# A change to a kernel

A Trainium2 kernel in raw Bass. Each change is traced through the code before it is run; then its result is given, and at the end why.

## The inputs

The reference program's inputs, by name, type and shape:

~~~text
x: float32 [8, 256, 1024]
itok_B_0_2: int32 [8]
itok_B_0_23: int32 [8]
L0_cond_W: float32 [1024, 1024]
L0_cond_lora_A: float32 [5, 1024, 32]
L0_cond_lora_B_w: float32 [1024, 32]
L1_cond_W: float32 [1024, 1024]
L1_cond_b: float32 [1024]
L1_cond_lora_As: float32 [32, 1024, 16]
L1_cond_lora_Bs: float32 [32, 16, 1024]
~~~

## The kernel

This version passes the check below. Parts that the changes do not touch are left out, as marked.

~~~python
from contextlib import ExitStack
import concourse.bass as bass
from concourse import mybir
ACT = mybir.ActivationFunctionType
ALU = mybir.AluOpType
BF16 = mybir.dt.bfloat16
F32 = mybir.dt.float32
F32R = mybir.dt.float32r
B, T, D, RA, RB, NL, NS = 8, 256, 1024, 32, 16, 5, 32
S0, S1 = 0.5, 2.0
K = D // 128
H = K // 2
U = RA + RB
NWARM = 7
class Order:
    def __init__(self, names):
        self.names = list(names)
        self.at = {n: i + 1 for i, n in enumerate(self.names)}
        assert len(self.at) == len(self.names)
PIECES = [(0, 256), (256, 512)]
def loads():
    out = []
    for k in range(H):
        out += [("B21", k, 0)] + [("A12", k, p) for p in range(2 if k == 0 else 1)]
    for k in range(H):
        out += [("B11", k, 0), ("A11", k, 0)]
    out.append(("B0", 0, 0))
    for k in range(H):
        out += [(q, k, 0) for q in ("A21", "A22", "B12", "B22")]
    return out
def lora_kernel(nc, xT, w0, w1T, la, lb, las, lbs, bias, i0, i1, out):
    def batch_steps(b):
        if b == 0:
            return ["P1", "P5", "P6", "P2a", "P7", "P2", "P3", "D", "P4", "U"]
        if b + 1 < B:
            return ["P1", "P5", "P6", "P2", "P7", "D", "U", "P3", "P4"]
        return ["P1", "P5", "P6", "P2a", "P7", "P2", "D", "P3", "P4"]
    pe_names = (
        [("m2", i) for i in range(H)] + [("m1", i) for i in range(H)] + [("GT", 0), ("T",), ("BP", 0)]
        + [(p, i) for p in ("m6", "m5", "m7") for i in range(H)] + [("GTa",), ("BP", 1), ("GT", 1)]
# ... lines 41 to 44 left out
        pe_names += [(n, b + 1) if n == "U" else (n, b) for n in batch_steps(b) if n != "P2a"]
    pe_at = Order(pe_names).at
    one = lambda q, ks=range(H): [(q, k, k + 1) for k in ks]
    two = lambda q, ks=(0, 2): [(q, k, k + 2) for k in ks]
    h = lambda l: [("H",) + t for t in l]
    l_ = lambda l: [("L",) + t for t in l]
    act_prog, dve_prog = [("TAB",)], [("WM",)]
# ... lines 52 to 89 left out
    dve_prog += l_(two("M11")) + [("TML",), ("B1L",)] + [("M22", i) for i in range(H)] + l_(two("S4") + two("T4"))
    act_prog += h([("M22", 0, 2)]) + [("BT", 1)] + h([("M22", 2, 4)]) + [("GTS", 1)] + [("BQ", 1, q) for q in (1, 2, 3)]
    dve_prog += l_([("M22", 0, 2)]) + [("BR", 1)] + l_([("M22", 2, 4)]) + [("RG", g, c) for c in range(2) for g in range(2)]
    act_prog += [("xH", 0, 0)] + [("GR", j) for j in range(2)] + [("xH", 0, 1), ("aH", 0), ("gH", 0), ("RH", 0)]
    dve_prog += [("xL", 0, 0), ("M12", 0), ("xL", 0, 1), ("SA", 0, 1), ("aL", 0), ("SA", 0, 3), ("gL", 0)]
    for i in range(H):
        dve_prog += ([("M12", i)] if i > 0 else []) + ([("SA", 0, 2)] if i == 0 else [("SA", 0, 4)] if i == 1 else l_([("V1", i - 2, i - 1)]))
        dve_prog += [("V1", i), ("V3", i)] + ([("RL", 0)] if i == 1 else [])
# ... lines 98 to 100 left out
    dve_prog += l_([("V1", 2, 3)]) + [("SL", 0, 1)] + l_([("V1", 3, 4), ("V3", 0, 2)]) + [("SL", 0, 2)] + l_(two("V2"))
    act_prog += [("SH", 0, 3), ("SH", 0, 4), ("E1", 0)] + h([("M21", 3, 4)]) + [("UH", 0), ("E2", 0)]
    dve_prog += l_([("V3", 2, 4)]) + [("SL", 0, 3), ("SL", 0, 4)] + l_(one("M21")) + [("V4", i) for i in range(H)]
    dve_prog += [("U2", 0), ("UT", 0), ("UL", 0)] + l_([("V4", 0, 2)])
    act_prog += h(two("V4")) + [("xH", 1, 0), ("E3", 0), ("aH", 1), ("gH", 1), ("xH", 1, 1)]
    dve_prog += [("C22a", 0)] + l_([("V4", 2, 4)]) + [("xL", 1, 0), ("xL", 1, 1), ("C11", 0), ("aL", 1), ("gL", 1), ("C22b", 0)]
    act_prog += [("SH", 1, n) for n in range(1, 5)] + [("E4", 0), ("UH", 1), ("E1", 1), ("RH", 1)]
    dve_prog += [("SL", 1, n) for n in range(1, 5)] + [("C12", 0), ("U2", 1), ("UT", 1), ("UL", 1), ("RL", 1)]
    for b in range(1, B):
        more = b + 1 < B
        act_prog += [("E1", b)] if b > 1 else []
        if more:
            act_prog += [("aH", b + 1), ("gH", b + 1), ("xH", b + 1, 0), ("E2", b), ("xH", b + 1, 1)]
            dve_prog += [("aL", b + 1), ("gL", b + 1), ("xL", b + 1, 0), ("C11", b), ("xL", b + 1, 1)]
        else:
            act_prog.append(("E2", b))
        act_prog.append(("E3", b))
        dve_prog += [("C22a", b), ("C22b", b)]
        if not more:
            dve_prog.append(("C11", b))
        if more:
            act_prog += [("UH", b + 1)] + [("SH", b + 1, n) for n in range(1, 5)]
            dve_prog += [("U2", b + 1), ("UT", b + 1), ("UL", b + 1)] + [("SL", b + 1, n) for n in range(1, 4)]
        act_prog.append(("E4", b))
        dve_prog.append(("C12", b))
        if more:
            act_prog.append(("RH", b + 1))
            dve_prog += [("SL", b + 1, 4), ("RL", b + 1)]
    act_at, dve_at = Order(act_prog).at, Order(dve_prog).at
    H_at = {(n[1], k): v for n, v in act_at.items() if n[0] == "H" for k in range(n[2], n[3])}
    L_at = {(n[1], k): v for n, v in dve_at.items() if n[0] == "L" for k in range(n[2], n[3])}
    H_at["A12", 0], L_at["A12", 0] = act_at["HP", 1], dve_at["LP", 1]
    XBANK, ZBANK, YBANK, DBANK, UBANK = (5, 1), 6, 7, 0, 4
    ctx = ExitStack()
    with ctx:
        sem = lambda n: ctx.enter_context(nc.semaphore(n))
        base = -(-nc.sbuf_base // 64) * 64
        arena = ctx.enter_context(nc.sbuf_tensor("arena", [128, (nc.sbuf_usable_end - base) // 4 - 16], F32))
        def at(name, shape, dt, offset):
            return nc.alloc_sbuf_tensor_at(name, [128] + shape, dt, offset=base + offset)
        oR = {q: 8192 * n for n, q in enumerate(("A11", "B12", "A21", "A22", "B11", "B22", "A12", "B21"))}
# ... lines 142 to 145 left out
        oQ = 65536 + 6 * 16384
# ... lines 147 to 149 left out
        SH = at("SH", [4, 2, H, 128], F32R, oS["e"])
        zo = [at(f"zo{n}", [512], F32, oR["A21"] + 2048 * i) for i, n in enumerate(("11", "12", "22", "21"))]
        Rg = at("Rg", [2, D], F32, oR["B11"])
        G = at("G", [K, B * RB], F32, oR["B22"])
        R = at("R", [D], F32R, oR["B22"] + 4096)
        ones = at("ones", [T], F32, oR["B22"] + 4096)
# ... lines 156 to 163 left out
        W = at("W", [K, 96], F32R, oQ + 32768)
# ... lines 165 to 169 left out
        THL = at("THL", [2, B, RA], F32R, oQ + 44032)
# ... lines 171 to 174 left out
        Bt = at("Bt", [512], F32, oQ + 46080)
        ident = at("ident", [128], F32, oQ + 48128)
        mask = at("mask", [B], F32, oQ + 48640)
        xraw = at("xraw", [K, T], F32, oQ + 8192)
        X1 = at("X1", [2, H, T], F32R, oQ + 16384)
        X2 = [at("X20", [2, H, T], F32R, oQ + 24576), at("X21", [2, H, T], F32R, oQ)]
        slot = at("slot", [K, 176], F32R, oQ + 32768)
        STA = [at(f"STA{i}", [T], F32R, oQ + 38400 + 2048 * i) for i in range(2)]
        STB = [at(f"STB{i}", [T], F32R, oQ + 39424 + 2048 * i) for i in range(2)]
        Rraw = at("Rraw", [D], F32, oQ + 42496)
        rawA0 = at("rawA0", [K, RA], F32, oQ + 46592)
        tmp = at("tmp", [T], F32, oQ + 47616)
        HOME = {"A12": "b", "B21": "d", "A11": "a", "B11": "c", "S2": "e", "T2": "f", "S3": "a", "T3": "f", "S1": "c",
                "A22": "d", "B22": "e", "T1": "b", "S4": "a", "T4": "b", "M22": "c", "V1": "f", "V2": "b", "V3": "a",
                "V4": "d"}
        FROM = {"S3": "A11", "T3": "B12", "S1": "A21", "T1": "B11", "S4": "A12", "T4": "B21", "M22": "A22", "V3": "A21",
                "V4": "A22"}
        def home(q):
            return {"M11": MM11, "M21": MM21}[q] if q in ("M11", "M21") else slots[HOME[q]]
        def source(q, lo, hi):
            if q in ("S2", "V1"):
                return low["e" if q == "S2" else "f"][:, lo:hi, :]
            if q == "T2":
                return low["f"][:, lo:hi, :]
            if q in ("M11", "V2"):
                return M11[:, lo:hi, :]
            if q == "M21":
                return bank[lo][:, :].unsqueeze(1)
            return raw[FROM.get(q, q)][:, lo:hi, :]
        bank = [ctx.enter_context(nc.psum_tensor(f"bank{i}", [128, 512], F32)) for i in range(8)]
        s_pe, s_act, s_dve = sem("s_pe"), sem("s_act"), sem("s_dve")
        s_pool = sem("s_pool")
        d_w = {l: sem("d_{}_{}_{}".format(*l)) for l in loads()}
        d_A1, d_B1, d_bias, d_one = sem("d_las"), sem("d_lbs"), sem("d_bias"), sem("d_one")
        d_x, d_a0, d_R, d_Rv = sem("d_x"), sem("d_a0"), sem("d_R"), sem("d_Rv")
        d_z = [sem(f"d_z{i}") for i in range(4)]
        d_sum = {(n, k): sem(f"d_{n}_{k}") for n in ("I_A22", "I_B22") for k in range(2, H)}
        d_sum |= {(n, k): sem(f"d_{n}_{k}") for n in ("S1", "U2P5", "V2") for k in range(H)}
        pool_prog = ["id0", "ident", "mk0", "mk1", "mask", "wz"]
        pool_prog += ["slot", "Rraw", "ones", "v0"]
        pool_prog += [("SA", b, n) for b in range(1, B) for n in (1, 3, 2, 4)]
        pool_at = Order([n for n in pool_prog if n != "v0"]).at
        def x_quarters():
            return (xraw[:, k:k + H, c:c + 128] for c in (0, 128) for k in (0, H))
        block = ctx.enter_context(nc.Block())
        @block.gpsimd
        def _(eng):
            eng.memset(ident[:, :], 0.0).then_inc(s_pool, 1)
            eng.wait_ge(s_pool, pool_at["id0"])
            eng.affine_select(out=ident[:, :], in_=ident[:, :], compare_op=ALU.not_equal, fill=1.0, base=0,
                              pattern=[[-1, 128]], channel_multiplier=1).then_inc(s_pool, 1)
            eng.memset(mask[:, :], S0).then_inc(s_pool, 1)
            eng.wait_ge(s_pool, pool_at["mk0"])
            eng.affine_select(out=mask[:, :], in_=mask[:, :], compare_op=ALU.is_ge, fill=0.0, base=0,
                              pattern=[[-RB, B]], channel_multiplier=1).then_inc(s_pool, 1)
            eng.wait_ge(s_pool, pool_at["mk1"])
            eng.affine_select(out=mask[:, :], in_=mask[:, :], compare_op=ALU.is_ge, fill=0.0, base=RB - 1,
                              pattern=[[RB, B]], channel_multiplier=-1).then_inc(s_pool, 1)
            eng.memset(Ws[:, :, 0:RA].bitcast(F32), 0.0)
            eng.memset(W[:, :, 0:RA].bitcast(F32), 0.0).then_inc(s_pool, 1)
            ia1 = nc.values_load_multi_w_load_instructions(
                i1[0:1, 0:B], engines=(mybir.EngineType.Pool,), min_val=0, max_val=NS - 1)[1]
            for b in range(B):
                eng.dma_start(rawA1[:, b, :, :], las[bass.ds(ia1[b], 1), :, :, :].rearrange(
                    "o p k r -> p (o k) r")).then_inc(d_A1, 16)
            def add(name, k, o, i):
                eng.dma_start(o, i, accum_op=ALU.add).then_inc(d_sum[name, k], 16)
            for k in range(H):
                if k > 1:
# ... lines 244 to 248 left out
                add("S1", k, raw["A21"][:, k, :], raw["A22"][:, k, :])
            eng.wait_ge(s_dve, L_at["T1", H - 1])
            for b in range(B):
                eng.dma_start(rawB1[RB * b:RB * (b + 1), :], lbs[bass.ds(ia1[b], 1), :, :].rearrange(
                    "o r n -> (o r) n")).then_inc(d_B1, 16)
            def load_v(b):
                if b >= 1:
                    eng.wait_ge(s_dve, dve_at["RL", b - 1])
                else:
                    eng.wait_ge(s_pool, pool_at["Rraw"])
                for o in (0, 64):
                    eng.dma_start(Rraw[o + 32:o + 48, :], lbs[bass.ds(ia1[b], 1), :, :].rearrange(
                        "o r n -> (o r) n")).then_inc(d_Rv, 16)
            tt = eng.tensor_tensor
            for k in range(H):
                eng.wait_ge(s_act, max(act_at["U2s", k], act_at["P5s", k]))
                add("U2P5", k, raw["A21"][:, k, :], raw["A22"][:, k, :])
            xa1, xa2, xb1, xb2 = x_quarters()
            for op in pool_prog[6:]:
                if op == "slot":
                    eng.wait_ge(s_pe, pe_at["BP", 1])
                    ins = eng.memset(slot[:, :, :].bitcast(F32), 0.0)
                elif op == "Rraw":
                    eng.wait_ge(s_dve, dve_at["RG", 1, 1])
                    ins = eng.memset(Rraw[:, :], 0.0)
                elif op == "ones":
                    for i in range(2):
                        eng.memset(STA[i][:, :].bitcast(F32), 0.0)
                        eng.memset(STB[i][:, :].bitcast(F32), 0.0)
                    ins = eng.memset(ones[:, :], 1.0)
                elif op == "v0":
                    load_v(0)
                    for k in range(H):
                        eng.wait_ge(s_dve, max(dve_at["V3", k], L_at["M11", k]))
                        add("V2", k, M11[:, k, :], raw["A21"][:, k, :])
                    continue
                else:
                    _, b, n = op
                    if n == 1:
                        load_v(b)
                    if n == 1:
                        eng.wait_ge(s_dve, dve_at["xL", b, 1])
                        ins = tt(xb2, xb1, xb2, ALU.add)
                    elif n == 3:
                        eng.wait_ge(s_pool, pool_at["SA", b, 1])
                        ins = tt(xb1, xa1, xb1, ALU.subtract)
                    elif n == 2:
                        eng.wait_ge(s_pool, pool_at["SA", b, 3])
                        ins = tt(xa1, xb2, xa1, ALU.subtract)
                    else:
# ... lines 299 to 301 left out
        def xhl(b, half, p, k, c):
            return (X1 if half == 0 else X2[b % 2])[:, p, k, c]
        def s_raw(n):
            k, c = {1: (H, 128), 2: (0, 0), 3: (0, 128), 4: (H, 0)}[n]
            return xraw[:, k:k + H, c:c + 128]
        @block.sync
        def _(eng):
            def load(q, k, p):
                if q == "B0":
                    o, i = rawB0[:, :, :], lb
                else:
                    r, c = H * (q in ("A12", "A22", "B21", "B22")), 512 * (q in ("A21", "A22", "B12", "B22"))
                    lo, hi = PIECES[p] if (q, k) == ("A12", 0) else (0, 512)
                    o = raw[q][:, k, lo:hi]
                    i = (w0 if q[0] == "A" else w1T)[128 * (r + k):128 * (r + k + 1), c + lo:c + hi]
                eng.dma_start(o, i).then_inc(d_w[q, k, p], 16)
# ... lines 318 to 321 left out
            def load_a0(b):
                if b >= 1:
                    eng.wait_ge(s_dve, dve_at["aL", b - 1])
                else:
                    eng.wait_ge(s_dve, dve_at["BR", 1])
                eng.dma_start(rawA0[:, :, :], la[bass.ds(ia0[b], 1), :, :, :].rearrange(
                    "o p k r -> p (o k) r")).then_inc(d_a0, 16)
            def load_x(b):
                if b >= 1:
                    eng.wait_ge(s_dve, dve_at["SL", b - 1, 4])
                else:
                    eng.wait_ge(s_pe, pe_at["GTa",])
                eng.dma_start(xraw[:, :, :], xT[b]).then_inc(d_x, 16)
            def load_r(b):
                g, q = divmod(b, 4)
                if b >= 1:
                    eng.wait_ge(s_dve, dve_at["RL", b - 1])
                for o in (0, 64):
                    eng.dma_start(Rraw[o:o + 32, :], Rg[32 * q:32 * q + 32, g, :]).then_inc(d_R, 16)
            def store(b, i, j, z):
                c = slice(512 * j, 512 * (j + 1))
                eng.dma_start(out[T * b + 128 * i:T * b + 128 * (i + 1), c], zo[z][:, :]).then_inc(d_z[z], 16)
            load_x(0)
            load_a0(0)
            eng.wait_ge(s_pool, pool_at["Rraw"])
            for o in (48, 112):
                eng.dma_start(Rraw[o:o + 1, :], bias).then_inc(d_bias, 16)
            load_r(0)
            eng.wait_ge(s_pool, pool_at["ones"])
            for i in range(2):
                for o in (48, 112):
                    eng.dma_start(STA[i][o:o + 1, :].bitcast(F32), ones[0:1, :]).then_inc(d_one, 16)
            load_a0(1)
            load_x(1)
            for b in range(B):
                if b + 1 < B:
                    load_r(b + 1)
                eng.wait_ge(s_dve, dve_at["C11", b])
                store(b, 0, 0, 0)
                if b + 2 < B:
                    load_a0(b + 2)
                eng.wait_ge(s_dve, dve_at["C22b", b])
                store(b, 1, 1, 2)
                eng.wait_ge(s_dve, dve_at["C12", b])
# ... lines 366 to 373 left out
        def _(eng):
            def copy(o, i, scale=1.0):
                return eng.activation(o, i, ACT.Copy, scale=scale)
            def wait_raw(q, lo, hi):
# ... lines 378 to 392 left out
                elif q == "M21":
                    eng.wait_ge(s_pe, pe_at["m4", lo])
            def wait_home(q, lo, hi):
                last = {"S3": ("GT", 0), "T1": ("GT", 0), "S1": ("BP", 0), "A22": ("BP", 0), "B22": ("m6", H - 1),
                        "T3": ("m6", H - 1), "S4": ("m7", H - 1), "T4": ("m5", H - 1), "M22": ("GTa",),
                        "V1": ("BP", 1), "V2": ("m4", H - 1), "V3": ("m3", H - 1), "V4": ("m4", H - 1)}
                if q in last:
                    eng.wait_ge(s_pe, pe_at[last[q]])
                elif q == "M11":
                    eng.wait_ge(s_dve, max(L_at["S3", k] for k in range(lo, hi)))
                elif q == "M21":
                    eng.wait_ge(s_dve, max(L_at["S4", k] for k in range(lo, hi)))
            for op in act_prog:
                k = op[0]
                if k == "TAB":
                    eng.wait_ge(s_dve, dve_at["WM",])
# ... lines 409 to 473 left out
                elif k == "GR":
                    j = op[1]
                    eng.wait_ge(s_pe, pe_at["TR", j])
                    eng.wait_ge(s_dve, L_at["B22", H - 1])
                    ins = copy(G[:, 4 * j:4 * j + 4, :].rearrange("p k n -> p (k n)"), bank[6 + j][:, :], S1)
                elif k == "RH":
                    b = op[1]
                    eng.wait_ge(d_bias, 32)
                    eng.wait_ge(d_R, 32 * (b + 1))
                    eng.wait_ge(d_Rv, 32 * (b + 1))
                    if b >= 1:
                        eng.wait_ge(s_pe, pe_at["P4", b - 1])
                    else:
                        eng.wait_ge(d_one, 64)
                    ins = copy(R[:, :], Rraw[:, :])
                elif k == "xH":
                    _, b, h = op
                    eng.wait_ge(d_x, 16 * (b + 1))
                    if b == 0:
                        eng.wait_ge(s_pe, pe_at[("TR", 1) if h else ("TB", 1, 1)])
                    elif h == 0:
                        eng.wait_ge(s_pe, pe_at["P1", b - 1])
                    elif b == 1:
                        eng.wait_ge(s_dve, dve_at["V4", H - 1])
                    else:
                        eng.wait_ge(s_pe, pe_at["P4", b - 2])
                    ins = copy(xhl(b, h, 0, slice(0, H), slice(0, T)), xraw[:, H * h:H * (h + 1), :])
                elif k == "aH":
                    b = op[1]
                    eng.wait_ge(d_a0, 16 * (b + 1))
                    if b == 0:
                        eng.wait_ge(s_pool, pool_at["slot"])
                    else:
                        eng.wait_ge(s_pe, pe_at["U", b - 1])
                    ins = copy(slot[:, :, 64:64 + RA], rawA0[:, :, :])
                elif k == "gH":
                    b = op[1]
                    if b == 0:
                        eng.wait_ge(s_act, act_at["GR", 1])
                    ins = copy(slot[:, :, 64 + RA:64 + U], G[:, :, RB * b:RB * (b + 1)])
                elif k == "SH":
                    _, b, n = op
                    if b == 0:
                        eng.wait_ge(s_dve, dve_at["SA", 0, n])
                        eng.wait_ge(s_pe, pe_at["m3", H - 1])
                    else:
                        eng.wait_ge(s_pool, pool_at["SA", b, n])
                        eng.wait_ge(s_pe, pe_at[{1: "P5", 2: "P6", 3: "P7", 4: "P3"}[n], b - 1])
                    ins = copy(SH[:, n - 1, 0, :, :], s_raw(n))
                elif k == "UH":
                    b = op[1]
                    eng.wait_ge(s_pe, pe_at["U", b])
                    if b >= 2:
                        eng.wait_ge(s_pe, pe_at["P4", b - 2])
                    else:
                        eng.wait_ge(d_one, 64)
                    ins = copy(STA[b % 2][0:U, :], bank[UBANK][0:U, 0:T])
                elif k in ("E1", "E2", "E3", "E4"):
                    b = op[1]
                    z = int(k[1]) - 1
                    eng.wait_ge(s_pe, pe_at[("P1", "P6", "P7", "P4")[z], b])
                    if b >= 1:
                        eng.wait_ge(d_z[z], 16 * b)
                    else:
                        eng.wait_ge(s_dve, L_at["V3", z])
                    ins = copy(zo[z][:, :], bank[XBANK[b % 2]][:, :])
                ins.then_inc(s_act, 1)
        @block.vector
        def _(eng):
            def rest(o, i, h):
                return eng.tensor_tensor(o, i, h.bitcast(F32), ALU.subtract)
            for op in dve_prog:
# ... lines 546 to 588 left out
                    ins = eng.tensor_tensor(raw["A12"][:, i, :], raw["A12"][:, i, :], low["e"][:, i, :], ALU.subtract)
# ... lines 590 to 609 left out
                    ins = eng.tensor_tensor(raw["B21"][:, i, :], raw["B21"][:, i, :], low["f"][:, i, :], ALU.subtract)
# ... lines 611 to 679 left out
                elif k == "RG":
                    _, g, c = op
                    eng.wait_ge(s_pe, pe_at["TB", g, c])
                    eng.wait_ge(s_act, act_at["BQ", c, 3])
                    ins = eng.tensor_tensor(Rg[:, g, 512 * c:512 * (c + 1)], bank[4 + 2 * g + c][:, :],
                                            Brep[:, 512 * c:512 * (c + 1)], ALU.add)
                elif k == "RL":
                    eng.wait_ge(s_act, act_at["RH", op[1]])
                    ins = rest(R[64:128, :], Rraw[64:128, :], R[64:128, :])
                elif k == "xL":
                    _, b, h = op
                    eng.wait_ge(s_act, act_at["xH", b, h])
                    a = slice(0, H), slice(0, T)
                    ins = rest(xhl(b, h, 1, *a), xraw[:, H * h:H * (h + 1), :], xhl(b, h, 0, *a))
                elif k == "SA":
                    n = op[2]
                    xa1, xa2, xb1, xb2 = x_quarters()
                    eng.wait_ge(s_dve, dve_at[{1: ("xL", 0, 1), 3: ("SA", 0, 1), 2: ("SA", 0, 3), 4: ("SA", 0, 2)}[n]])
                    o, i0_, i1_, f = {1: (xb2, xb1, xb2, ALU.add), 3: (xb1, xa1, xb1, ALU.subtract),
                                      2: (xa1, xb2, xa1, ALU.subtract), 4: (xa2, xa2, xa1, ALU.subtract)}[n]
# ... lines 700 to 703 left out
                    ins = rest(SH[:, n - 1, 1, :, :], s_raw(n), SH[:, n - 1, 0, :, :])
                elif k == "aL":
                    eng.wait_ge(s_act, act_at["aH", op[1]])
                    ins = rest(slot[:, :, 128:128 + RA], rawA0[:, :, :], slot[:, :, 64:64 + RA])
                elif k == "gL":
                    b = op[1]
                    eng.wait_ge(s_act, act_at["gH", b])
                    ins = rest(slot[:, :, 128 + RA:128 + U], G[:, :, RB * b:RB * (b + 1)], slot[:, :, 64 + RA:64 + U])
                elif k == "U2":
                    b = op[1]
                    eng.wait_ge(s_act, act_at["UH", b])
                    ins = eng.tensor_copy(STA[b % 2][64:64 + U, :], bank[UBANK][0:U, 0:T])
                elif k == "UT":
                    ins = rest(tmp[0:U, :], bank[UBANK][0:U, 0:T], STA[op[1] % 2][0:U, :])
                elif k == "UL":
                    b = op[1]
                    eng.wait_ge(s_dve, dve_at["UT", b])
                    ins = eng.tensor_tensor(STB[b % 2][0:U, :], bank[UBANK][64:64 + U, 0:T], tmp[0:U, :], ALU.add)
                elif k in ("C11", "C22a", "C22b", "C12"):
                    b = op[1]
                    z, bk, n = {"C11": (0, ZBANK, "P2"), "C22a": (2, YBANK, "P5"), "C22b": (2, DBANK, "D"),
                                "C12": (1, YBANK, "P3")}[k]
                    eng.wait_ge(s_pe, pe_at[n, b])
                    if k == "C22b":
                        eng.wait_ge(s_dve, dve_at["C22a", b])
                    else:
                        eng.wait_ge(s_act, act_at[("E1", "E2", "E3")[z], b])
                    ins = eng.tensor_tensor(zo[z][:, :], bank[bk][:, :], zo[z][:, :], ALU.add)
                ins.then_inc(s_dve, 1)
        @block.tensor
        def _(eng):
            mm = eng.matmul
            signals = []
            def done(ins, *name):
                signals.append(name)
                ins.then_inc(s_pe, 1)
# ... lines 740 to 743 left out
            PASSES = ((0, 0), (0, 1), (1, 0))
# ... lines 745 to 817 left out
            def second_gt(halves):
                for m0 in halves:
                    for n, (x, y) in enumerate(PASSES):
                        for m in range(m0, m0 + H):
                            w, q = (A1[:, x, m, :], slots["c"]) if m < H else (A1d[:, x, m - H, :], slots["d"])
                            ins = mm(bank[7][:, :], w, q[:, y, m % H, :], start=(n == 0 and m == 0),
                                     stop=(n == 2 and m == K - 1), skip_group_check=True)
                return ins
# ... lines 826 to 853 left out
            def transposes():
                eng.wait_ge(s_act, act_at["GTS", 1])
                for j in range(2):
                    eng.wait_ge(s_dve, dve_at["RG", 1, j])
                    for n in range(4):
                        i = 4 * j + n
                        ins = eng.transpose(bank[6 + j][:, 128 * n:128 * (n + 1)], gts[:, 128 * i:128 * (i + 1)], ident[:, :])
                    done(ins, "TR", j)
            def third(i):
                if i == 1:
                    transposes()
                eng.wait_ge(s_dve, dve_at["RG", *divmod(i, 2)])
                if i >= 2:
                    eng.wait_ge(s_act, act_at["GR", i - 2])
            by_columns("m3", third, "S4", "B22", H, True)
            by_columns("m4", lambda i: eng.wait_ge(s_dve, dve_at["M22", i]), "A22", "T4", 0, False)
            TA, TB_ = slice(0, 128), slice(128, 256)
            def low_rank(b):
                eng.wait_ge(s_dve, dve_at["xL", b, 1])
                eng.wait_ge(s_dve, dve_at["gL", b])
                if b == 0:
                    eng.wait_ge(s_dve, dve_at["M12", UBANK - H])
                else:
                    eng.wait_ge(s_dve, dve_at["UL", b - 1])
                for p in range(2):
                    for k in range(K):
                        w = slot[:, k, 64:176] if p == 0 else slot[:, k, 0:112]
                        ins = mm(bank[UBANK][0:112, 0:T], w, xhl(b, k // H, p, k % H, slice(0, T)),
                                 start=(p == 0 and k == 0), stop=(p == 1 and k == K - 1))
                done(ins, "U", b)
            def product(bk, x, m, start, lead=None, stop=True, passes=range(3)):
                for n in passes:
                    px, pm = ((1, 0), (0, 1), (0, 0))[n]
                    for k in range(H):
                        if lead is not None:
                            lead(n, k)
                        ins = mm(bk[:, :], x(px, k), m(pm, k), start=(start and n == 0 and k == 0),
                                 stop=(stop and n == 2 and k == H - 1), skip_group_check=True)
                return ins
            def delta(bk, b, tok, j, start=False):
                c = slice(512 * j, 512 * (j + 1))
                mm(bk[:, :], STB[b % 2][:, tok], R[:, c], start=start, stop=False, skip_group_check=True)
                return mm(bk[:, :], STA[b % 2][:, tok], R[:, c], start=False, stop=True, skip_group_check=True)
            low_rank(0)
            for b in range(B):
                bX, bZ, bY, bD = bank[XBANK[b % 2]], bank[ZBANK], bank[YBANK], bank[DBANK]
# ... lines 900 to 903 left out
                def made(q):
                    if b > 0:
                        return None
                    def lead(p, k):
                        if p == 0:
                            eng.wait_ge(s_act, H_at[q, k])
                        elif p == 1:
                            eng.wait_ge(s_dve, L_at[q, k])
                    return lead
                for step in batch_steps(b):
# ... lines 914 to 943 left out
                    elif step == "P7":
                        eng.wait_ge(s_act, act_at["E2", b])
                        eng.wait_ge(s_dve, dve_at["SL", b, 3])
                        ins = product(bX, s[3], m_("V3"), False, made("V3"))
                    elif step == "D":
                        if b >= 1:
                            eng.wait_ge(s_dve, dve_at["C22b", b - 1])
                        else:
                            eng.wait_ge(s_dve, dve_at["V4", DBANK])
                        ins = delta(bD, b, TB_, 1, start=True)
                    elif step == "U":
                        low_rank(b + 1)
                        continue
                    elif step == "P3":
                        eng.wait_ge(s_dve, dve_at["C22a", b])
                        eng.wait_ge(s_dve, dve_at["SL", b, 4])
                        product(bY, s[4], m_("M22"), False, made("M22"), stop=False)
                        ins = delta(bY, b, TA, 1)
                    elif step == "P4":
                        eng.wait_ge(s_act, act_at["E3", b])
                        product(bX, xb2, m_("V4"), False, made("V4"), stop=False)
                        ins = delta(bX, b, TB_, 0)
                    done(ins, step, b)
            assert signals == [tuple(n) for n in pe_names]
_INS = ["xT", "w0", "w1T", "la", "lb", "las", "lbs", "bias", "i0", "i1"]
def kernel(**inputs):
# ... lines 970 to 987 left out
    args = [nc.dram_tensor(n, arrays[n].shape, mybir.dt.from_np(arrays[n].dtype), kind="ExternalInput").ap()
            for n in _INS]
    out = nc.dram_tensor("out", (B * T, D), F32, kind="ExternalOutput").ap()
# ... lines 991 to 994 left out
~~~

## The check

Each version is built for the chip and then run in the instruction-level simulator with its race detector on. The run must end, and the outputs must be finite and agree with the reference within bounds. A version can fail by a data race, a semaphore race, a deadlock, NaN or inf, wrong values, a read of memory that it has not written, or a refusal by the build. The simulator fills memory that was never written with NaN and refuses most reads of bytes that still belong to an earlier tile.

## Change 1, to the kernel above

~~~diff
--- before.py
+++ after.py
@@ -31,10 +31,10 @@
 def lora_kernel(nc, xT, w0, w1T, la, lb, las, lbs, bias, i0, i1, out):
     def batch_steps(b):
         if b == 0:
-            return ["P1", "P5", "P6", "P2a", "P7", "P2", "P3", "D", "P4", "U"]
+            return ["P1", "P5", "P6", "P2a", "P7", "P2", "P3", "D", "R", "P4", "U"]
         if b + 1 < B:
-            return ["P1", "P5", "P6", "P2", "P7", "D", "U", "P3", "P4"]
-        return ["P1", "P5", "P6", "P2a", "P7", "P2", "D", "P3", "P4"]
+            return ["P1", "P5", "P6", "P2", "P7", "D", "U", "R", "P3", "P4"]
+        return ["P1", "P5", "P6", "P2a", "P7", "P2", "D", "R", "P3", "P4"]
     pe_names = (
         [("m2", i) for i in range(H)] + [("m1", i) for i in range(H)] + [("GT", 0), ("T",), ("BP", 0)]
         + [(p, i) for p in ("m6", "m5", "m7") for i in range(H)] + [("GTa",), ("BP", 1), ("GT", 1)]
@@ -90,8 +90,8 @@
     dve_prog += l_(two("M11")) + [("TML",), ("B1L",)] + [("M22", i) for i in range(H)] + l_(two("S4") + two("T4"))
     act_prog += h([("M22", 0, 2)]) + [("BT", 1)] + h([("M22", 2, 4)]) + [("GTS", 1)] + [("BQ", 1, q) for q in (1, 2, 3)]
     dve_prog += l_([("M22", 0, 2)]) + [("BR", 1)] + l_([("M22", 2, 4)]) + [("RG", g, c) for c in range(2) for g in range(2)]
-    act_prog += [("xH", 0, 0)] + [("GR", j) for j in range(2)] + [("xH", 0, 1), ("aH", 0), ("gH", 0), ("RH", 0)]
-    dve_prog += [("xL", 0, 0), ("M12", 0), ("xL", 0, 1), ("SA", 0, 1), ("aL", 0), ("SA", 0, 3), ("gL", 0)]
+    act_prog += [("xH", 0, 0)] + [("GR", j) for j in range(2)] + [("BH",), ("xH", 0, 1), ("aH", 0), ("gH", 0), ("RH", 0)]
+    dve_prog += [("xL", 0, 0), ("M12", 0), ("xL", 0, 1), ("SA", 0, 1), ("aL", 0), ("SA", 0, 3), ("gL", 0), ("BL",)]
     for i in range(H):
         dve_prog += ([("M12", i)] if i > 0 else []) + ([("SA", 0, 2)] if i == 0 else [("SA", 0, 4)] if i == 1 else l_([("V1", i - 2, i - 1)]))
         dve_prog += [("V1", i), ("V3", i)] + ([("RL", 0)] if i == 1 else [])
@@ -101,31 +101,35 @@
     dve_prog += l_([("V1", 2, 3)]) + [("SL", 0, 1)] + l_([("V1", 3, 4), ("V3", 0, 2)]) + [("SL", 0, 2)] + l_(two("V2"))
     act_prog += [("SH", 0, 3), ("SH", 0, 4), ("E1", 0)] + h([("M21", 3, 4)]) + [("UH", 0), ("E2", 0)]
     dve_prog += l_([("V3", 2, 4)]) + [("SL", 0, 3), ("SL", 0, 4)] + l_(one("M21")) + [("V4", i) for i in range(H)]
-    dve_prog += [("U2", 0), ("UT", 0), ("UL", 0)] + l_([("V4", 0, 2)])
-    act_prog += h(two("V4")) + [("xH", 1, 0), ("E3", 0), ("aH", 1), ("gH", 1), ("xH", 1, 1)]
-    dve_prog += [("C22a", 0)] + l_([("V4", 2, 4)]) + [("xL", 1, 0), ("xL", 1, 1), ("C11", 0), ("aL", 1), ("gL", 1), ("C22b", 0)]
+    dve_prog += [("UT", 0), ("U2", 0), ("UL", 0)] + l_([("V4", 0, 2)])
+    act_prog += h(two("V4")) + [("RC", 0, g) for g in range(4)] + [("xH", 1, 0), ("E3", 0), ("aH", 1), ("gH", 1), ("xH", 1, 1)]
+    dve_prog += [("C22a", 0)] + [("UC", 0, g) for g in range(4)] + l_([("V4", 2, 4)]) + [("xL", 1, 0), ("xL", 1, 1)]
+    dve_prog += [("aL", 1), ("gL", 1), ("C11", 0), ("C22b", 0)]
     act_prog += [("SH", 1, n) for n in range(1, 5)] + [("E4", 0), ("UH", 1), ("E1", 1), ("RH", 1)]
-    dve_prog += [("SL", 1, n) for n in range(1, 5)] + [("C12", 0), ("U2", 1), ("UT", 1), ("UL", 1), ("RL", 1)]
+    dve_prog += [("SL", 1, n) for n in range(1, 5)] + [("C12", 0), ("UT", 1), ("U2", 1), ("UL", 1), ("RL", 1)]
+    dve_prog += [("UC", 1, g) for g in range(4)]
     for b in range(1, B):
         more = b + 1 < B
         act_prog += [("E1", b)] if b > 1 else []
+        act_prog += [("RC", b, g) for g in range(4)]
         if more:
             act_prog += [("aH", b + 1), ("gH", b + 1), ("xH", b + 1, 0), ("E2", b), ("xH", b + 1, 1)]
-            dve_prog += [("aL", b + 1), ("gL", b + 1), ("xL", b + 1, 0), ("C11", b), ("xL", b + 1, 1)]
+            dve_prog += [("aL", b + 1), ("gL", b + 1), ("xL", b + 1, 0), ("xL", b + 1, 1)]
         else:
             act_prog.append(("E2", b))
         act_prog.append(("E3", b))
-        dve_prog += [("C22a", b), ("C22b", b)]
-        if not more:
-            dve_prog.append(("C11", b))
+        dve_prog.append(("C22a", b))
         if more:
             act_prog += [("UH", b + 1)] + [("SH", b + 1, n) for n in range(1, 5)]
-            dve_prog += [("U2", b + 1), ("UT", b + 1), ("UL", b + 1)] + [("SL", b + 1, n) for n in range(1, 4)]
+            dve_prog += [("UT", b + 1), ("U2", b + 1), ("UL", b + 1)]
+        dve_prog += [("C11", b), ("C22b", b)]
+        if more:
+            dve_prog += [("SL", b + 1, n) for n in range(1, 4)]
         act_prog.append(("E4", b))
         dve_prog.append(("C12", b))
         if more:
             act_prog.append(("RH", b + 1))
-            dve_prog += [("SL", b + 1, 4), ("RL", b + 1)]
+            dve_prog += [("SL", b + 1, 4), ("RL", b + 1)] + [("UC", b + 1, g) for g in range(4)]
     act_at, dve_at = Order(act_prog).at, Order(dve_prog).at
     H_at = {(n[1], k): v for n, v in act_at.items() if n[0] == "H" for k in range(n[2], n[3])}
     L_at = {(n[1], k): v for n, v in dve_at.items() if n[0] == "L" for k in range(n[2], n[3])}
@@ -175,12 +179,16 @@
         Bt = at("Bt", [512], F32, oQ + 46080)
         ident = at("ident", [128], F32, oQ + 48128)
         mask = at("mask", [B], F32, oQ + 48640)
+        mk = at("mk", [1], F32, oQ + 48832)
+        braw = at("braw", [D], F32, oR["B21"])
+        bhl = at("bhl", [2, D], F32R, oR["A12"])
         xraw = at("xraw", [K, T], F32, oQ + 8192)
         X1 = at("X1", [2, H, T], F32R, oQ + 16384)
         X2 = [at("X20", [2, H, T], F32R, oQ + 24576), at("X21", [2, H, T], F32R, oQ)]
-        slot = at("slot", [K, 176], F32R, oQ + 32768)
-        STA = [at(f"STA{i}", [T], F32R, oQ + 38400 + 2048 * i) for i in range(2)]
-        STB = [at(f"STB{i}", [T], F32R, oQ + 39424 + 2048 * i) for i in range(2)]
+        slot = at("slot", [K, 128], F32R, oQ + 32768)
+        STA = [at(f"STA{i}", [T], F32R, oQ + 36864 + 1536 * i) for i in range(2)]
+        STC = [at(f"STC{i}", [128], F32R, oQ + 37888 + 1536 * i) for i in range(2)]
+        RC = at("RC", [512], F32R, oQ + 39936)
         Rraw = at("Rraw", [D], F32, oQ + 42496)
         rawA0 = at("rawA0", [K, RA], F32, oQ + 46592)
         tmp = at("tmp", [T], F32, oQ + 47616)
@@ -206,12 +214,13 @@
         s_pool = sem("s_pool")
         d_w = {l: sem("d_{}_{}_{}".format(*l)) for l in loads()}
         d_A1, d_B1, d_bias, d_one = sem("d_las"), sem("d_lbs"), sem("d_bias"), sem("d_one")
+        d_bb = sem("d_bb")
         d_x, d_a0, d_R, d_Rv = sem("d_x"), sem("d_a0"), sem("d_R"), sem("d_Rv")
         d_z = [sem(f"d_z{i}") for i in range(4)]
         d_sum = {(n, k): sem(f"d_{n}_{k}") for n in ("I_A22", "I_B22") for k in range(2, H)}
         d_sum |= {(n, k): sem(f"d_{n}_{k}") for n in ("S1", "U2P5", "V2") for k in range(H)}
-        pool_prog = ["id0", "ident", "mk0", "mk1", "mask", "wz"]
-        pool_prog += ["slot", "Rraw", "ones", "v0"]
+        pool_prog = ["id0", "ident", "mk0", "mk1", "mask", "wz", "mka", "mkb", "mkc"]
+        pool_prog += ["slot", "RC", "ones", "v0"]
         pool_prog += [("SA", b, n) for b in range(1, B) for n in (1, 3, 2, 4)]
         pool_at = Order([n for n in pool_prog if n != "v0"]).at
         def x_quarters():
@@ -232,6 +241,13 @@
                               pattern=[[RB, B]], channel_multiplier=-1).then_inc(s_pool, 1)
             eng.memset(Ws[:, :, 0:RA].bitcast(F32), 0.0)
             eng.memset(W[:, :, 0:RA].bitcast(F32), 0.0).then_inc(s_pool, 1)
+            eng.memset(mk[:, :], -1.0).then_inc(s_pool, 1)
+            eng.wait_ge(s_pool, pool_at["mka"])
+            eng.affine_select(out=mk[:, :], in_=mk[:, :], compare_op=ALU.is_ge, fill=0.0, base=-(96 + RB),
+                              pattern=[[0, 1]], channel_multiplier=1).then_inc(s_pool, 1)
+            eng.wait_ge(s_pool, pool_at["mkb"])
+            eng.memset(mk[64:96, :], -1.0).then_inc(s_pool, 1)
+            eng.wait_ge(s_pool, pool_at["mkc"])
             ia1 = nc.values_load_multi_w_load_instructions(
                 i1[0:1, 0:B], engines=(mybir.EngineType.Pool,), min_val=0, max_val=NS - 1)[1]
             for b in range(B):
@@ -254,27 +270,25 @@
             def load_v(b):
                 if b >= 1:
                     eng.wait_ge(s_dve, dve_at["RL", b - 1])
-                else:
-                    eng.wait_ge(s_pool, pool_at["Rraw"])
-                for o in (0, 64):
-                    eng.dma_start(Rraw[o + 32:o + 48, :], lbs[bass.ds(ia1[b], 1), :, :].rearrange(
+                    eng.wait_ge(s_act, act_at["RC", b - 1, 3])
+                for o in (96, 112):
+                    eng.dma_start(Rraw[o:o + RB, :], lbs[bass.ds(ia1[b], 1), :, :].rearrange(
                         "o r n -> (o r) n")).then_inc(d_Rv, 16)
             tt = eng.tensor_tensor
             for k in range(H):
                 eng.wait_ge(s_act, max(act_at["U2s", k], act_at["P5s", k]))
                 add("U2P5", k, raw["A21"][:, k, :], raw["A22"][:, k, :])
             xa1, xa2, xb1, xb2 = x_quarters()
-            for op in pool_prog[6:]:
+            for op in pool_prog[9:]:
                 if op == "slot":
                     eng.wait_ge(s_pe, pe_at["BP", 1])
                     ins = eng.memset(slot[:, :, :].bitcast(F32), 0.0)
-                elif op == "Rraw":
+                elif op == "RC":
                     eng.wait_ge(s_dve, dve_at["RG", 1, 1])
-                    ins = eng.memset(Rraw[:, :], 0.0)
+                    ins = eng.memset(RC[:, :].bitcast(F32), 0.0)
                 elif op == "ones":
                     for i in range(2):
-                        eng.memset(STA[i][:, :].bitcast(F32), 0.0)
-                        eng.memset(STB[i][:, :].bitcast(F32), 0.0)
+                        eng.memset(STC[i][:, :].bitcast(F32), 0.0)
                     ins = eng.memset(ones[:, :], 1.0)
                 elif op == "v0":
                     load_v(0)
@@ -284,7 +298,7 @@
                     continue
                 else:
                     _, b, n = op
-                    if n == 1:
+                    if n == 4:
                         load_v(b)
                     if n == 1:
                         eng.wait_ge(s_dve, dve_at["xL", b, 1])
@@ -336,21 +350,29 @@
                 g, q = divmod(b, 4)
                 if b >= 1:
                     eng.wait_ge(s_dve, dve_at["RL", b - 1])
-                for o in (0, 64):
+                else:
+                    eng.wait_ge(s_dve, dve_at["RG", 1, 1])
+                for o in (0, 32, 64):
                     eng.dma_start(Rraw[o:o + 32, :], Rg[32 * q:32 * q + 32, g, :]).then_inc(d_R, 16)
             def store(b, i, j, z):
                 c = slice(512 * j, 512 * (j + 1))
                 eng.dma_start(out[T * b + 128 * i:T * b + 128 * (i + 1), c], zo[z][:, :]).then_inc(d_z[z], 16)
             load_x(0)
             load_a0(0)
-            eng.wait_ge(s_pool, pool_at["Rraw"])
-            for o in (48, 112):
-                eng.dma_start(Rraw[o:o + 1, :], bias).then_inc(d_bias, 16)
+            eng.wait_ge(s_dve, L_at["T4", H - 1])
+            eng.dma_start(braw[0:1, :], bias).then_inc(d_bias, 16)
             load_r(0)
             eng.wait_ge(s_pool, pool_at["ones"])
-            for i in range(2):
-                for o in (48, 112):
-                    eng.dma_start(STA[i][o:o + 1, :].bitcast(F32), ones[0:1, :]).then_inc(d_one, 16)
+            for g in range(4):
+                for i in range(2):
+                    r = slice(32 * g + RB, 32 * g + RB + 2)
+                    eng.dma_start(STC[i][r, :].bitcast(F32), ones[0:2, 0:128]).then_inc(d_one, 16)
+            eng.wait_ge(s_dve, dve_at["BL",])
+            for g in range(4):
+                for x in range(2):
+                    r = 32 * g + RB + x
+                    eng.dma_start(RC[r:r + 1, :].bitcast(F32),
+                                  bhl[0:1, x, 512 * (g % 2):512 * (g % 2 + 1)].bitcast(F32)).then_inc(d_bb, 16)
             load_a0(1)
             load_x(1)
             for b in range(B):
@@ -402,6 +424,7 @@
                     eng.wait_ge(s_dve, max(L_at["S3", k] for k in range(lo, hi)))
                 elif q == "M21":
                     eng.wait_ge(s_dve, max(L_at["S4", k] for k in range(lo, hi)))
+                    eng.wait_ge(d_bb, 128)
             for op in act_prog:
                 k = op[0]
                 if k == "TAB":
@@ -476,15 +499,26 @@
                     eng.wait_ge(s_pe, pe_at["TR", j])
                     eng.wait_ge(s_dve, L_at["B22", H - 1])
                     ins = copy(G[:, 4 * j:4 * j + 4, :].rearrange("p k n -> p (k n)"), bank[6 + j][:, :], S1)
+                elif k == "BH":
+                    eng.wait_ge(d_bias, 16)
+                    eng.wait_ge(s_dve, L_at["S4", H - 1])
+                    ins = copy(bhl[0:1, 0, :], braw[0:1, :])
+                elif k == "RC":
+                    _, b, g = op
+                    eng.wait_ge(d_Rv, 32 * (b + 1))
+                    if b >= 1:
+                        eng.wait_ge(s_pe, pe_at["R", b - 1])
+                    else:
+                        eng.wait_ge(s_pool, pool_at["RC"])
+                    ins = copy(RC[32 * g:32 * g + RB, :], Rraw[96:96 + RB, 512 * (g % 2):512 * (g % 2 + 1)])
                 elif k == "RH":
                     b = op[1]
-                    eng.wait_ge(d_bias, 32)
-                    eng.wait_ge(d_R, 32 * (b + 1))
+                    eng.wait_ge(d_R, 48 * (b + 1))
                     eng.wait_ge(d_Rv, 32 * (b + 1))
                     if b >= 1:
                         eng.wait_ge(s_pe, pe_at["P4", b - 1])
                     else:
-                        eng.wait_ge(d_one, 64)
+                        eng.wait_ge(d_one, 128)
                     ins = copy(R[:, :], Rraw[:, :])
                 elif k == "xH":
                     _, b, h = op
@@ -505,12 +539,13 @@
                         eng.wait_ge(s_pool, pool_at["slot"])
                     else:
                         eng.wait_ge(s_pe, pe_at["U", b - 1])
-                    ins = copy(slot[:, :, 64:64 + RA], rawA0[:, :, :])
+                    ins = copy(slot[:, :, 0:RA], rawA0[:, :, :])
                 elif k == "gH":
                     b = op[1]
                     if b == 0:
                         eng.wait_ge(s_act, act_at["GR", 1])
-                    ins = copy(slot[:, :, 64 + RA:64 + U], G[:, :, RB * b:RB * (b + 1)])
+                    ins = copy(slot[:, :, 96:128].rearrange("p k (d r) -> p k d r", d=2),
+                               G[:, :, RB * b:RB * (b + 1)].unsqueeze(2).to_broadcast([128, K, 2, RB]))
                 elif k == "SH":
                     _, b, n = op
                     if b == 0:
@@ -525,9 +560,7 @@
                     eng.wait_ge(s_pe, pe_at["U", b])
                     if b >= 2:
                         eng.wait_ge(s_pe, pe_at["P4", b - 2])
-                    else:
-                        eng.wait_ge(d_one, 64)
-                    ins = copy(STA[b % 2][0:U, :], bank[UBANK][0:U, 0:T])
+                    ins = copy(STA[b % 2][:, :], bank[UBANK][:, 0:T])
                 elif k in ("E1", "E2", "E3", "E4"):
                     b = op[1]
                     z = int(k[1]) - 1
@@ -685,7 +718,12 @@
                                             Brep[:, 512 * c:512 * (c + 1)], ALU.add)
                 elif k == "RL":
                     eng.wait_ge(s_act, act_at["RH", op[1]])
-                    ins = rest(R[64:128, :], Rraw[64:128, :], R[64:128, :])
+                    eng.wait_ge(s_pool, pool_at["mkc"])
+                    ins = eng.scalar_tensor_tensor(out=R[64:128, :], in0=R[64:128, :].bitcast(F32), scalar=mk[64:128, 0:1],
+                                                   in1=Rraw[64:128, :], op0=ALU.mult, op1=ALU.add)
+                elif k == "BL":
+                    eng.wait_ge(s_act, act_at["BH",])
+                    ins = rest(bhl[0:1, 1, :], braw[0:1, :], bhl[0:1, 0, :])
                 elif k == "xL":
                     _, b, h = op
                     eng.wait_ge(s_act, act_at["xH", b, h])
@@ -704,24 +742,33 @@
                     ins = rest(SH[:, n - 1, 1, :, :], s_raw(n), SH[:, n - 1, 0, :, :])
                 elif k == "aL":
                     eng.wait_ge(s_act, act_at["aH", op[1]])
-                    ins = rest(slot[:, :, 128:128 + RA], rawA0[:, :, :], slot[:, :, 64:64 + RA])
+                    ins = rest(slot[:, :, RA:2 * RA], rawA0[:, :, :], slot[:, :, 0:RA])
                 elif k == "gL":
                     b = op[1]
                     eng.wait_ge(s_act, act_at["gH", b])
-                    ins = rest(slot[:, :, 128 + RA:128 + U], G[:, :, RB * b:RB * (b + 1)], slot[:, :, 64 + RA:64 + U])
+                    ins = rest(slot[:, :, 64:64 + RB], G[:, :, RB * b:RB * (b + 1)], slot[:, :, 96:96 + RB])
+                elif k == "UT":
+                    eng.wait_ge(s_act, act_at["UH", op[1]])
+                    ins = rest(tmp[:, :], bank[UBANK][:, 0:T], STA[op[1] % 2][:, :])
                 elif k == "U2":
                     b = op[1]
-                    eng.wait_ge(s_act, act_at["UH", b])
-                    ins = eng.tensor_copy(STA[b % 2][64:64 + U, :], bank[UBANK][0:U, 0:T])
-                elif k == "UT":
-                    ins = rest(tmp[0:U, :], bank[UBANK][0:U, 0:T], STA[op[1] % 2][0:U, :])
+                    eng.wait_ge(s_dve, dve_at["UT", b])
+                    ins = eng.tensor_copy(STA[b % 2][64:96, :], bank[UBANK][0:RA, 0:T])
                 elif k == "UL":
                     b = op[1]
                     eng.wait_ge(s_dve, dve_at["UT", b])
-                    ins = eng.tensor_tensor(STB[b % 2][0:U, :], bank[UBANK][64:64 + U, 0:T], tmp[0:U, :], ALU.add)
+                    ins = eng.tensor_tensor(STA[b % 2][32:64, :], bank[UBANK][32:64, 0:T], tmp[0:RA, :], ALU.add)
+                elif k == "UC":
+                    _, b, g = op
+                    eng.wait_ge(s_dve, dve_at["UT", b])
+                    if b < 2:
+                        eng.wait_ge(d_one, 128)
+                    t = slice(128 * (g // 2), 128 * (g // 2 + 1))
+                    ins = eng.tensor_tensor(STC[b % 2][32 * g:32 * g + RB, :], bank[UBANK][64:64 + RB, t],
+                                            tmp[96:96 + RB, t], ALU.add)
                 elif k in ("C11", "C22a", "C22b", "C12"):
                     b = op[1]
-                    z, bk, n = {"C11": (0, ZBANK, "P2"), "C22a": (2, YBANK, "P5"), "C22b": (2, DBANK, "D"),
+                    z, bk, n = {"C11": (0, ZBANK, "R"), "C22a": (2, YBANK, "P5"), "C22b": (2, DBANK, "R"),
                                 "C12": (1, YBANK, "P3")}[k]
                     eng.wait_ge(s_pe, pe_at[n, b])
                     if k == "C22b":
@@ -874,11 +921,10 @@
                 if b == 0:
                     eng.wait_ge(s_dve, dve_at["M12", UBANK - H])
                 else:
-                    eng.wait_ge(s_dve, dve_at["UL", b - 1])
+                    eng.wait_ge(s_dve, dve_at["UC", b - 1, 3])
                 for p in range(2):
                     for k in range(K):
-                        w = slot[:, k, 64:176] if p == 0 else slot[:, k, 0:112]
-                        ins = mm(bank[UBANK][0:112, 0:T], w, xhl(b, k // H, p, k % H, slice(0, T)),
+                        ins = mm(bank[UBANK][:, 0:T], slot[:, k, :], xhl(b, k // H, p, k % H, slice(0, T)),
                                  start=(p == 0 and k == 0), stop=(p == 1 and k == K - 1))
                 done(ins, "U", b)
             def product(bk, x, m, start, lead=None, stop=True, passes=range(3)):
@@ -892,8 +938,7 @@
                 return ins
             def delta(bk, b, tok, j, start=False):
                 c = slice(512 * j, 512 * (j + 1))
-                mm(bk[:, :], STB[b % 2][:, tok], R[:, c], start=start, stop=False, skip_group_check=True)
-                return mm(bk[:, :], STA[b % 2][:, tok], R[:, c], start=False, stop=True, skip_group_check=True)
+                return mm(bk[:, :], STA[b % 2][:, tok], R[:, c], start=start, stop=True, skip_group_check=True)
             low_rank(0)
             for b in range(B):
                 bX, bZ, bY, bD = bank[XBANK[b % 2]], bank[ZBANK], bank[YBANK], bank[DBANK]
@@ -954,6 +999,14 @@
                     elif step == "U":
                         low_rank(b + 1)
                         continue
+                    elif step == "R":
+                        eng.wait_ge(s_act, max(act_at["E3", b], act_at["RC", b, 3]))
+                        eng.wait_ge(s_dve, max(dve_at["C22a", b], dve_at["UC", b, 3]))
+                        if b == 0:
+                            eng.wait_ge(d_bb, 128)
+                        for g, bk in enumerate((bZ, bY, bX, bD)):
+                            r = slice(32 * g, 32 * g + 32)
+                            ins = mm(bk[:, :], STC[b % 2][r, :], RC[r, :], start=False, stop=True, skip_group_check=True)
                     elif step == "P3":
                         eng.wait_ge(s_dve, dve_at["C22a", b])
                         eng.wait_ge(s_dve, dve_at["SL", b, 4])
~~~

### Trace

1. The hunks, in order.
   - Step "R" enters `batch_steps` before P4 (b=0) or before P3 (b≥1).
   - `BH`, `BL`, `RC` and `UC` enter the ACT and DVE programs. UT moves ahead of U2, and C11/C22b move later.
   - New tensors are `mk`, `braw`, `bhl`, `STC` and `RC`. `slot` shrinks to 128 columns, STA moves, and STB goes.
   - `d_bb` is added. Pool gains mka/mkb/mkc, the Rraw memset becomes an RC memset, and load_v moves to n==4.
   - Sync loads three Rg copies (d_R 48 per batch), `braw`, the ones rows and the bias rows.
   - RH gets new waits, and aH, gH, UH, RL, aL, gL, U2, UT and UL get new operands. C11/C22b wait on R. `low_rank` uses M=128 and `delta` becomes one matmul.

2. Space. slot is 8·128·4 = 4096 bytes, oQ+32768..36864. STA0 is 36864..37888, STC0 37888..38400, STA1 38400..39424, STC1 39424..39936, and RC 39936..41984. Rraw starts at 42496, so these are disjoint. All lie inside bytes that the old slot/STA/STB used. mk takes 48832..48836, above mask (ends 48672) and tmp (ends 48640). oQ is 163840, so mk ends at base+212676. The 208 KiB in the Trainium skill's SBUF page is 212992, leaving 316 bytes for base. The exact usable end is not printed.

3. Is early data overwritten under the new layout? Pool's `"RC"` op waits `RG 1,1`, and the STC memsets follow it. The old code cleared 38400..46592 after that same wait and slot's old range after BP 1. STA is no longer cleared, and its first writer is UH 0 after U 0. `UH` now writes all 128 rows, and `low_rank` produces all 128, so nothing stays unwritten.

4. Rraw rows. Rg goes to 0..95, lbs to 96..111 and 112..127: full cover. Three DMAs give 48 per batch and two give 32, matching `48 * (b + 1)` and `32 * (b + 1)`. load_v(0) lost its own wait, but Pool has already passed `RG 1,1` before "v0". load_r(0) waits it directly. Batch b+1 is issued only after RL b, with load_v also after RC b,3, so no count is filled early.

5. mk. The affine value is p−112; rows 112..127 keep −1, others become 0, then `mk[64:96]` is −1. The three Pool writes are chained by mka, mkb and mkc. `pool_prog[9:]` skips six old names plus three. RL then gives rows 64..95 = Rlo, 96..111 = 0·R + V = V rounded, and 112..127 = Vlo. in0, the scalar and in1 all start at partition 64, so no cross-quadrant pair of inputs exists.

6. Arithmetic. slot columns are a hi, a lo, g lo, 16 zeros, g hi, g hi. UH rounds the bank; U2 puts u hi in rows 64..95, and UL puts bank 32..63 + tmp 0..31 in 32..63. The dot with R is uhi·Rhi + ulo·Rhi + uhi·Rlo + ghi·Vhi + ghi·Vlo. The missing glo·Vhi is in STC rows 32g..+15: `bank[64:80]` plus `tmp[96:112]`. Rows 16 and 17 are ones against bias hi and lo. Rows 18..31 are zero on both sides. The term glo·Vlo is second order.

7. Halves. g=0..3 map to Z (tokens 0, columns 0), Y (0,1), X (1,0), D (1,1). P3 uses (TA,1), P4 (TB_,0) and D (TB_,1), which agree. Is R's sum lost? All use start=False, and P3 and P4 follow with start=False.

8. Are bX and bY altered before their intermediate reads? R waits E3 b and C22a b, which closes it. C11 and C22b wait R. For b=0 P3 precedes R and of PE's steps `C12` waits only P3; but DVE runs C11 0 and C22b 0, both waiting R 0, before C12 0. E4 waits P4, after R.

9. Cycle check, b=0. PE R 0 needs E3 0, RC 0,3, C22a 0, UC 0,3 and d_bb. ACT runs H V4, RC 0, xH 1,0, E3 0. xH 1,0 needs load_x(1), which needs SL 0,4, earlier than C22a 0 on DVE. UC 0 follows C22a 0 and needs UT 0. C11 0 follows both. U 1 needs xL 1,1, gL 1 and UC 0,3, all before it. Closed.

10. Middle trip b=3. PE runs D, U 4, R 3, P3, P4. UC 3 ended the previous DVE loop. DVE runs xL 4, C22a 3, UT 4 (needs UH 4, needs U 4), then C11 3 (needs R 3). U 4 precedes R 3 and needs only earlier entries. ACT reaches SH 4,4 waiting P3 3; R 3 needs only E3 and RC from it, both earlier. Pool load_v(4) waits RL 3 and RC 3,3, and RC 3 precedes SH 4,4 on ACT.

11. Last trip b=7. ACT runs E1, RC, E2, E3, E4; DVE C22a, C11, C22b, C12; UC 7 is at the end of loop 6. Nothing waits on b=8.

12. Reuse hazards. UC b+1 overwrites the STC read by R b−1; C11 b on DVE has waited R b. RC b waits R b−1. `low_rank` waits UC b−1,3 before rewriting bank 4. UT waits UH, and UC, UL and U2 wait UT, so ACT and DVE do not meet in bank 4. The UT-before-U2 swap keeps UT's read of STA ahead of the overwrite.

13. Bias staging. braw covers B21 and bhl A12. T4's last low step follows its high one, and S4 precedes it. BH waits d_bias and `S4`; BL waits BH; eight DMAs wait BL and raise d_bb to 128. M21's home waits S4, consistent with MM21 over A12 and B21, and now waits d_bb 128. MM21's address and M12's destination are left out. d_bb depends on BL, which depends only on BH and earlier DVE work: no cycle with H M21.

14. Ones. Eight DMAs give d_one 128. UC for b<2 waits it, so PE inherits it. R aliases `ones`, and RH 0 waits 128. UH's removed wait guarded STA rows that no DMA writes now.

15. Legality. R's operands start at 0, 32, 64 and 96 on 32 rows, positions that the TensorE page allows. The PSUM page warns of two row tiles in one bank; here each tile has its own bank. gH's output is partition plus three free dimensions. UC and UL each take one PSUM input, within the page's one.

16. The waits inside P2 are left out; by name C11 b−1, UL and RL would still resolve, and U2 still stands before UL.

17. No printed line shows a fault. The riskiest new access is R's late addition to bY in batch 0, closed by C11 0 and C22b 0 waiting `R` ahead of C12 0. Next is bhl under M21, closed by `eng.wait_ge(d_bb, 128)`. The forecast is a pass, with residual doubt over unseen placements and P2's waits.

Verdict before the run: it passes the check (chance of passing: 77 in 100).

### Result

The version passed the check.

## Why change 1 passed

A near version failed with a data race:

~~~text
RaceCondition: Serialization hazard (Pool instruction with Q7 core 0 writing SBUF partitions 64-79 then Pool instruction with Q7 core 4 writing SBUF partitions 64-79): the earlier instruction is Pool instruction #15 and engine Pool is only synchronized with Pool instructions through #14 when the current instruction issues; two Q7 cores both reading, or both writing, the same 16 SBUF partitions at the same time can corrupt data and hang the Pool engine (seen on trn2 hardware). Make the Pool engine wait for the earlier instruction's completion before it issues the current one.
Earlier instruction:
[cut]
~~~

From that version to this one:

~~~diff
--- before.py
+++ after.py
@@ -248,4 +248,5 @@
             eng.wait_ge(s_pool, pool_at["mkb"])
             eng.memset(mk[64:96, :], -1.0).then_inc(s_pool, 1)
+            eng.wait_ge(s_pool, pool_at["mkc"])
             ia1 = nc.values_load_multi_w_load_instructions(
                 i1[0:1, 0:B], engines=(mybir.EngineType.Pool,), min_val=0, max_val=NS - 1)[1]
~~~

The risk lies between two Pool instructions with different start partitions. In `eng.memset(mk[64:96, :], -1.0)` the Q7 cores are counted from partition 64, so core 0 writes 64-79 and core 1 writes 80-95. A Pool instruction that starts at partition 0 gives 64-79 to core 4. The next Pool compute in the printed code is `eng.memset(slot[:, :, :].bitcast(F32), 0.0)`, which starts at 0.

Its own wait is `pe_at["BP", 1]`, on `s_pe`; no printed line makes that depend on the `mk` write. The added `eng.wait_ge(s_pool, pool_at["mkc"])` does: Pool issues nothing more until the partial memset has completed.

The near version lacks only that line. Its message names core 0 then core 4 on partitions 64-79, with Pool synchronized only through #14 when #15 matters. The later half of the pair is cut; the `slot` memset is the likely one. The bytes need not overlap. The message states the rule: two cores must not write the same 16 partitions at once. The GPSIMD page agrees that consecutive Pool instructions are no barrier between cores. In the reverse direction, core 4 of the `affine_select` and core 0 of the memset are kept apart by the `mkb` wait.

On a chip. No chip run of this version is shown, and a pass in the simulator leaves that open.

The trace in hindsight. The pass was forecast, but no step tested the Q7 core map; step 5 came nearest and treated `mk` by its values and bytes.

Step 5, "chained by mka, mkb and mkc": the three writes have two waits between them, `mka` and `mkb`; `mkc` orders whatever Pool issues next.

Step 7, "P3 and P4 follow": in batch 0 P3 precedes R, as step 8 then says.

Step 13, "braw covers B21": `braw` takes 4096 of its 8192 bytes.

Step 17 ranks R's late add and `bhl` as riskiest, missing the Pool hazard.

Steps 13 and 16 lean on left-out lines, step 16 by guess. The pass settles the SBUF end in step 2 and, for the simulator, the placement of MM21 and P2's waits.

To carry over. When a change adds a Pool compute instruction on a partition slice that does not start at 0, map its Q7 cores from that start and check for a completion wait between it and the Pool instructions before and after it, even where their bytes differ.
